# A change to a kernel

A Trainium2 kernel in raw Bass. Each change is traced through the code before it is run; then its result is given, and at the end why.

## The inputs

From the reference program:

~~~python
kernel_name = 'mk_gnn_preln_d4_gnn_r16_a83d61'
~~~

The reference program's inputs, by name, type and shape:

~~~text
x: float32 [3125, 128]
src: int32 [50000]
dst: int32 [50000]
edge_weight: float32 [50000]
L0_gnn_W0: float32 [128, 64]
L0_gnn_b0: float32 [64]
L0_gnn_W1: float32 [128, 64]
L0_gnn_b1: float32 [64]
L0_gnn_fc0: float32 [64, 1]
L0_gnn_bf0: float32 [1]
L0_gnn_fc1: float32 [64, 1]
L0_gnn_bf1: float32 [1]
L1_gnn_W_lin: float32 [128, 128]
L1_gnn_b_lin: float32 [128]
L1_gnn_W_att: float32 [256, 4]
L1_gnn_b_att: float32 [4]
L2_gnn_Wq1: float32 [128, 512]
L2_gnn_bq1: float32 [512]
L2_gnn_Wk1: float32 [128, 512]
L2_gnn_bk1: float32 [512]
L2_gnn_Wv1: float32 [128, 512]
L2_gnn_bv1: float32 [512]
L2_gnn_Ws1: float32 [128, 512]
L2_gnn_bs1: float32 [512]
L2_gnn_Wq2: float32 [512, 256]
L2_gnn_bq2: float32 [256]
L2_gnn_Wk2: float32 [512, 256]
L2_gnn_bk2: float32 [256]
L2_gnn_Wv2: float32 [512, 256]
L2_gnn_bv2: float32 [256]
L2_gnn_Ws2: float32 [512, 128]
L2_gnn_bs2: float32 [128]
L3_gnn_ln_gamma: float32 [128]
L3_gnn_ln_beta: float32 [128]
L3_gnn_W: float32 [128, 256]
L3_gnn_b: float32 [128]
~~~

## The kernel

This version passes the check below. Parts that the changes do not touch are left out, as marked.

~~~python
import concourse.bass as bass
from concourse import mybir
from contextlib import ExitStack
class Steps:
    def __init__(self, eng, sem, i, per, first=0):
        self.eng, self.sem, self.start, self.per, self.n = eng, sem, i * per + first, per, 0
    def did(self, ins):
        self.n += 1
        ins.then_inc(self.sem, 1)
    def link(self, ins):
        self.did(ins)
        self.eng.wait_ge(self.sem, self.start + self.n)
    def end(self):
        assert self.n == self.per, (self.n, self.per)
def gnn_stack(nc, a, out):
    f32, bf16, i32 = mybir.dt.float32, mybir.dt.bfloat16, mybir.dt.int32
    ALU, ACT, AX = mybir.AluOpType, mybir.ActivationFunctionType, mybir.AxisListType.X
    ds = bass.ds
    x_in, src_in, dst_in, w_in = a["x"], a["src"], a["dst"], a["edge_weight"]
    P, F = 128, 128
    N, E = x_in.shape[0], src_in.shape[0]
    NB = -(-N // P)
    NFULL = N // P
    NREST = N - NFULL * P
    NP = NB * P
    J = 400
    HU = 8
# ... lines 28 to 30 left out
    QU = 4
    S4 = 4
    U = S4 * HU
    G = -(-(E // P + NB) // U)
    T = G * U
    TQ = T // 4
# ... lines 37 to 51 left out
    with ctx:
        def sb(name, shape, dt=f32):
            return ctx.enter_context(nc.sbuf_tensor(name, shape, dt))
        def sem(name):
            return ctx.enter_context(nc.semaphore(name))
        def dram(name, shape, dt=f32):
            return nc.dram_tensor(name, shape, dt, kind="Internal").ap()
        RW = (3, 2)
# ... lines 60 to 76 left out
        rec = [sb("rec_s", [P, T, RW[0]]), sb("rec_d", [P, T, RW[1]])]
        blk = [sb("block_of_tile_s", [P, T], i32), sb("block_of_tile_d", [P, T], i32)]
        alpha = sb("alpha", [P, T, 4])
        ident = sb("ident", [P, P])
        iota_f = sb("iota_f", [P, P])
        pidx = sb("pidx", [P, 1])
# ... lines 83 to 85 left out
        zero_s = sb("zero_s", [P, P], bf16)
        def view(base, at, shape, dt=f32):
            n = 1
            for s in shape:
                n *= s
            words = n if dt in (f32, i32) else n // 2
            v = base[:, at:at + words]
            if dt != f32:
                v = v.bitcast(dt)
            if len(shape) == 2:
                v = v.rearrange("p (a b) -> p a b", a=shape[0])
            if len(shape) == 3:
                v = v.rearrange("p (a b c) -> p a b c", a=shape[0], b=shape[1])
            return v
        def carve(at, shape, dt=f32):
            return view(work, at, shape, dt)
        accf = acc[:, :, :].rearrange("p a b -> p (a b)")
        bigf = big[:, :, :].rearrange("p a b -> p (a b)")
        ring = carve(0, [U, F])
# ... lines 105 to 107 left out
        oh = carve(4480, [S4 * HU, P])
# ... lines 109 to 140 left out
        earlier = carve(7296, [2, HU * P], bf16)
# ... lines 142 to 159 left out
        flagT = bigf[:, t0 + T:t0 + 2 * T]
# ... lines 161 to 178 left out
        ones = bigf[:, o2 + 448:o2 + 448 + P]
# ... lines 180 to 189 left out
        idx_slot = sb("idx_slot", [P, U], i32)
# ... lines 191 to 196 stand in the diff
            return ohhi[:, s, :].rearrange("p (b k) -> p b k", k=HU)
        XR = 4 * P
        MASKS = 3076
        def masks(n):
            base, at = (accf, 0) if n < 2 else (bigf, 3 * NP)
# ... lines 202 to 207 left out
        keyS = accf[:, 9732:9732 + T]
        rows = accf[:, 10148:10148 + 12 * (TQ + 1)].rearrange("p (n r) -> p n r", n=12)
# ... lines 210 to 216 left out
        h_all, hn_all, msg_all = (accf[:, n * NP:(n + 1) * NP].rearrange("p (b f) -> p b f", f=F) for n in range(3))
# ... lines 218 to 221 left out
        ps = ctx.enter_context(nc.psum_tensor("ps", [P, 8, 512], f32))
        psf = ps[:, :, :].rearrange("p a b -> p (a b)")
# ... lines 224 to 229 stand in the diff
        node11 = sb("node11", [P, NB, 3, 4], bf16)
        sums = sb("sums", [P, NB, 4])
        tile_no = sb("tile_no", [P, 4])
        tile_cols = sb("tile_cols", [P, 3, 4])
        tmN = sb("tmN", [P, NB])
        rest = view(accf, 12000, [NB, 4])
# ... lines 236 to 284 left out
        brow = h2T[:, 128:384].rearrange("p (a b) -> p a b", a=2)
# ... lines 286 to 292 stand in the diff
        s_filled = sem("rec_dram_filled")
        s_sc = [sem(f"scattered{k}") for k in range(NS)]
        s_cp = sem("scatter_slots_filled")
        s_scd = sem("scatter_order_done")
        s_gate = sem("gate")
        s_rec = sem("rec_back")
        s_relf = sem("rel_compact")
        s_relp = sem("rel_transposed")
        s_rele = sem("rel_evac")
        s_relw = sem("rel_written")
        s_rows = [sem(f"rows_moved{k}") for k in range(S4)]
        s_rowsB = s_rows[0:2]
        s_relB = [sem("rel_rows0"), sem("rel_rows1")]
        s_dloB = s_rows[2:4]
        s_gath = [sem(f"gathered{k}") for k in range(S4)]
        s_out = sem("out_written")
        s_wt = sem("weights_loaded")
        s_wT = sem("weights_transposed")
        s_wTe = sem("weights_transposed_copied")
# ... lines 312 to 322 left out
        def ph(name):
            if name not in made:
                made[name] = sem(name)
            return made[name]
# ... lines 327 to 332 stand in the diff
        CLOSED = {"L0h1": 1, "L0h2": 2, "L1C": 3, "L2F": 4, "L3": 5}
# ... lines 334 to 346 left out
# ... lines 347 to 352 stand in the diff
# ... lines 353 to 360 left out
        def sm_turned_back(n, h, extras=False):
# ... lines 362 to 364 left out
        def half_no(i, h):
            return i * S4 + h
        def nth(name, i, h):
            return EARLIER.get(name, 0) * G * S4 + half_no(i, h)
        def sig(name, what):
            return ph(SHARED.get(name, name) + what)
# ... lines 371 to 378 stand in the diff
# ... lines 379 to 395 left out
        def each_half(eng, half):
            with eng.Fori(0, G) as i:
                for h in range(S4):
                    half(i, h)
        def ahead(eng, first, then):
            first(0, 0)
            with eng.Fori(0, G - 1) as i:
                for h in range(S4):
                    first(*((i, h + 1) if h < S4 - 1 else (i + 1, 0)))
                    then(i, h)
            for h in range(S4):
# ... lines 407 to 412 stand in the diff
        def _(sp):
            sp.wait_ge(s_pad, 1)
# ... lines 415 to 422 left out
            def key_rows(o):
                sp.wait_ge(ph("keyT_written"), 16 * o + 16)
                with sp.Fori(0, NG // 2) as i:
                    for s in (0, 1):
                        sp.wait_ge(ph("key_rows_used"), o * NG + i * 2 + s + 1)
# ... lines 428 to 434 stand in the diff
# ... lines 435 to 547 left out
                sp.dma_start(bl2[:, c:c + w], a[f"L2_gnn_b{nm}2"].partition_broadcast(P)).then_inc(ph("wl2"), 16)
# ... lines 549 to 555 stand in the diff
                for c in (0, QU):
# ... lines 557 to 559 left out
                    for k in range(QU):
                        sp.dma_start(ring[:, h * HU + c + k, :], rows_h2[:, ds(tiles[k] * F, F)]).then_inc(s_rows[h], 16)
# ... lines 562 to 567 left out
            def rel_row_l2d(i, h):
                sp.wait_ge(ph("rel_used"), rel_rounds["L2D"] * G * S4 + half_no(i, h) + 1)
# ... lines 570 to 598 left out
            for i in range(CH):
                sp.wait_ge(ph("node_filled"), FILLED["n3"] + i + 1)
                sp.dma_start(table_rows(t_h3, i), msg_all[:, i * CB:(i + 1) * CB, :]).then_inc(ph("node_rows"), 16)
# ... lines 602 to 605 left out
            sp.dma_start(out[NFULL * P:N, :], x[0:NREST, NFULL, :]).then_inc(s_out, 16)
            sp.wait_ge(s_out, 16 * CH + 16)
        @block.gpsimd
        def _(pool):
            nc.gpsimd.memset(ident[:, :], 0.0).then_inc(s_cst, 1)
            nc.gpsimd.memset(lower, 1.0).then_inc(s_cst, 1)
            nc.gpsimd.iota(iota_f[:, :], [[1, P]], base=0, channel_multiplier=0, allow_small_or_imprecise_dtypes=True).then_inc(s_cst, 1)
            nc.gpsimd.iota(pidx[:, :], [[0, 1]], base=0, channel_multiplier=1, allow_small_or_imprecise_dtypes=True).then_inc(s_cst, 1)
            nc.gpsimd.iota(bval, [[1, 26]], base=0, channel_multiplier=0, allow_small_or_imprecise_dtypes=True).then_inc(s_cst, 1)
# ... lines 615 to 621 stand in the diff
                                    base=0, pattern=[[-1, P]], channel_multiplier=1).then_inc(s_cst, 1)
            nc.gpsimd.affine_select(out=lower, in_=lower, compare_op=ALU.is_gt, fill=0.0,
                                    base=0, pattern=[[1, P]], channel_multiplier=-1).then_inc(s_cst, 1)
            def gate(s, n):
                pool.wait_ge(s, n)
                pool.sem_inc(s_gate, 1)
            def scatter(o):
                def slots(i, h, free):
# ... lines 630 to 636 left out
                    nc.gpsimd.tensor_copy(sc_idx[:, at], rowI[o][:, ds(j, HU)]).then_inc(s_cp, 1)
                    nc.gpsimd.tensor_copy(sc_rec[o][:, at, :], recE[o][:, ds(j, HU), :]).then_inc(s_cp, 1)
# ... lines 639 to 661 left out
            def gathers(name, o, table, width, landing, *ready):
                r = rounds[name]
                if name in RING and RING[name] == 0:
# ... lines 665 to 671 stand in the diff
                def fetch(h, ks):
                    for k in ks:
                        to = kv_slots(h)[:, k, :] if name == "L2D" else landing[:, h * HU + k, 0:width]
                        nc.gpsimd.indirect_dma_start(
                            to, None, table,
                            bass.IndirectOffsetOnAxis(ap=idx_slot[:, h * HU + k:h * HU + k + 1], axis=0)).then_inc(s_gath[h], 16)
                def half(i, h, nxt, again):
                    gate(ph("indices"), r * G * S4 + half_no(i, h) + 1)
                    if name in RING:
                        gate(ph("ring_free"), RING[name] + half_no(i, h) + 1)
                        if name == "L2A" and not (isinstance(i, int) and i == 0):
                            gate(s_rows[h], copied(i - 1, h))
                        if name == "L2D" and not (isinstance(i, int) and i == 0):
                            gate(s_rows[h], values_copied(i - 1, h))
                        if name == "L2D" and isinstance(i, int) and i == 0 and h >= 2:
                            gate(ph("n2b_evac"), NB + 2 + (h - 1) * HU)
                    elif not (isinstance(i, int) and i == 0):
                        gate(sig(name, "_product"), nth(name, i, h) + 1)
# ... lines 690 to 696 stand in the diff
                for h in range(S4):
                    half(0, h, (0, h + 1) if h < S4 - 1 else (1, 0), r > 0 or h == S4 - 1)
# ... lines 699 to 725 left out
            nc.gpsimd.tensor_tensor(picks[0:TQ, :, :], picks[0:TQ, :, :], passed[0:TQ, :, :], ALU.subtract).then_inc(ph("picks_made"), 1)
# ... lines 727 to 732 left out
            nc.gpsimd.memset(accf[:, 10148:11408], 0.0).then_inc(ph("L2C_zeroed"), 1)
# ... lines 734 to 739 left out
            gate(ph("sm_steps"), sm_step(1, "merged", 3))
            for at in (1028, 2052):
# ... lines 742 to 748 stand in the diff
            nc.gpsimd.memset(pw[:, 3, :], 0.0).then_inc(ph("L2C_zeroed"), 1)
            gate(ph("sm_back"), 4)
            gate(ph("extras_back"), 4)
            def spread(v, n):
                return v.unsqueeze(len(v.shape)).to_broadcast(list(v.shape) + [n])
            def one_hots_l2c(m, h, rel, weights, used):
# ... lines 755 to 758 left out
                nc.gpsimd.tensor_tensor(ohw[h].rearrange("p (k h j) -> p k h j", h=4, j=WN),
                                        in_window[:, s, :].rearrange("p (k j) -> p k j", j=WN).unsqueeze(2).to_broadcast([P, HU, 4, WN]),
                                        spread(weights, WN), ALU.mult).then_inc(ph("L2C_onehot"), 1)
# ... lines 762 to 767 left out
            for e in range(XH):
                at = slice(e * HU, (e + 1) * HU)
                one_hots_l2c(HALVES + e, e % S4, rel_x[:, at], alpha_x[:, at, :], True)
# ... lines 771 to 776 stand in the diff
            V = nc.vector
            flow = Steps(dve, ph("flow"), 0, 0)
# ... lines 779 to 785 left out
            link(V.memset(fill[1], 0.0))
# ... lines 787 to 793 stand in the diff
            link(V.tensor_scalar(padb[:, JM:JE], padb[:, JM:JE], flag0[:, 0:1], None, ALU.mult))
            link(V.tensor_copy(iota_s, iota_f[:, :]))
# ... lines 796 to 827 left out
            def count_tiles(o):
                with dve.Fori(0, NG // 2) as i:
                    for s in (0, 1):
                        dve.wait_ge(ph("counted"), o * NG + i * 2 + s + 1)
                        if o == 0:
                            at = ds(i * 2 * HU + s * HU, HU)
                            V.tensor_tensor(tile_innermost(s), lo16[:, at].unsqueeze(1).to_broadcast([P, P, HU]), iota16, ALU.is_equal)
                            V.tensor_tensor(high_innermost(s), hi16[:, at].unsqueeze(1).to_broadcast([P, NB, HU]), iota16[:, 0:NB, :],
                                            ALU.is_equal).then_inc(ph("tile_keys"), 1)
                        else:
                            V.tensor_tensor(ohlo[:, s * HU:(s + 1) * HU, :], bc(loF[o][:, ds(i * 2 * HU + s * HU, HU)], P),
                                            iota_s.unsqueeze(1).to_broadcast([P, HU, P]), ALU.is_equal)
                            high_one_hots(o, i, s).then_inc(ph("tile_keys"), 1)
# ... lines 841 to 850 stand in the diff
                link(V.tensor_tensor_scan(end_, til, til, 0.0, ALU.add, ALU.max))
                link(V.tensor_tensor(posf, end_, til, ALU.subtract))
# ... lines 853 to 872 left out
            def rows_of_edges(o):
# ... lines 874 to 889 left out
                def then(i, s):
                    g = o * NG + i * 2 + s
                    pos, posI = small[:, s, 8:16], small[:, s, 16:24].bitcast(i32)
                    low_, high_ = small[:, s, 24:32].bitcast(i32), small[:, s, 32:40].bitcast(i32)
                    v = lk[:, s, :].rearrange("p (k b) -> p k b", b=NB)
                    dve.wait_ge(ph("found"), g + 3)
                    place = Steps(dve, ph("place"), 0, 0)
                    place.start = g * 5
                    place.link(V.tensor_tensor(v, ps[:, 4 + s, 0:HU * NB].rearrange("p (k b) -> p k b", b=NB),
                                               ohhi[:, s, :].rearrange("p (k b) -> p k b", b=NB), ALU.mult))
                    dve.sem_inc(ph("found_used"), 1)
                    place.link(V.tensor_reduce(pos, v, AX, ALU.add))
                    place.link(V.tensor_tensor(posI, pos, padb[:, ds(i * 2 * HU + s * HU, HU)], ALU.add))
                    V.tensor_single_scalar(low_, posI, P - 1, ALU.bitwise_and)
                    V.tensor_single_scalar(high_, posI, 7, ALU.arith_shift_right).then_inc(ph("place"), 2)
                    dve.wait_ge(ph("place"), place.start + 5)
                    V.scalar_tensor_tensor(rowI[o][:, ds(i * 2 * HU + s * HU, HU)], low_, float(TP), high_, ALU.mult, ALU.add).then_inc(ph("rows_ready"), 1)
# ... lines 907 to 925 left out
                with dve.Fori(2 if o == 0 else 0, last) as i:
                    two_groups(i)
# ... lines 928 to 934 stand in the diff
# ... lines 935 to 942 left out
                s.link(V.tensor_tensor(to, xc, st[:, 40:40 + CB].unsqueeze(2).to_broadcast([P, CB, F]), ALU.mult))
# ... lines 944 to 952 stand in the diff
                        V.tensor_copy(pair, rec[o][:, tiles_of(i, h), 1:3]).then_inc(sig(name, "_weights"), 1)
                        dve.wait_ge(sig(name, "_weights"), m + 1)
                        for k in range(HU):
                            last = V.tensor_scalar(oh[:, h * HU + k, :], iota_p, pair[:, k, 0:1], pair[:, k, 1:2],
                                                   ALU.is_equal, ALU.mult)
                        last.then_inc(sig(name, "_onehot"), 1)
                    else:
                        one_hots(oh[:, h * HU:(h + 1) * HU, :], o, i, h, iota_p).then_inc(sig(name, "_onehot"), 1)
                each_half(dve, half)
            def records(o):
                dve.wait_ge(s_rec, 16 * (o + 1))
                V.tensor_copy(blk[o][:, :], mapI[o]).then_inc(s_relf, 1)
                V.tensor_copy(relF, rec[o][:, :, 1]).then_inc(s_relf, 1)
                dve.wait_ge(s_relf, o * 2 + 2)
                dve.sem_inc(ph("rel_ready"), 1)
# ... lines 968 to 973 left out
            with dve.Fori(0, CH) as i:
                s = Steps(dve, ph("node_dve"), i, NLN, DONE["n0"])
                dve.wait_ge(ph("node_turned"), TURNED["n0"] + i + 1)
                layer_norm(s, x[:, ds(i * CB, CB), :], lambda: dve.wait_ge(ph("node_root"), ROOTS["n0"] + i + 1))
# ... lines 978 to 1102 left out
            def windows_of_tiles():
# ... lines 1104 to 1110 stand in the diff
                link(V.tensor_single_scalar(endI, window_of[:, :], PER - 1, ALU.bitwise_or))
                link(V.tensor_copy(last, endI))
                link(V.tensor_tensor(last[:, 0:T - 1], window_of[:, 1:T], endI[:, 0:T - 1], ALU.min))
                link(V.tensor_tensor(gap, last, window_of[:, :], ALU.subtract))
# ... lines 1115 to 1124 stand in the diff
                shifted, shifted_x = extras_from.bitcast(i32), extras_to[0:1, 0:NX].bitcast(i32)
                link(V.tensor_single_scalar(shifted, window_of[:, :], 2, ALU.arith_shift_right))
# ... lines 1127 to 1130 left out
                for packed, strips in ((strips_of, window_of), (strips_x, window_x)):
# ... lines 1132 to 1138 stand in the diff
                link(V.tensor_scalar(keyS, blk[o][:, :], float(P), None, ALU.mult))
                link(V.tensor_tensor(keyS, keyS, rec[o][:, :, 1], ALU.add))
# ... lines 1141 to 1164 left out
            def softmax(n, H, show):
# ... lines 1166 to 1170 left out
                def spread(h):
                    link(V.tensor_tensor_scan(tot[0:R, h, back], brk[:, 1:XR + 1][:, back], run[0:R, h, back], -BIG, ALU.add, ALU.max))
# ... lines 1173 to 1333 left out
            def of_tiles(i, h):
# ... lines 1335 to 1452 left out
            def mix(i, h):
# ... lines 1454 to 1460 left out
                one_hots(ohv[:, s * HU:(s + 1) * HU, :], 1, i, h).then_inc(ph("L2F_onehot"), 1)
# ... lines 1462 to 1471 left out
            for i in range(CH):
                part = slice(i * CB, (i + 1) * CB)
                dve.wait_ge(ph("node_normed"), NORMED["n3b"] + (i + 1) * CB)
                link(V.tensor_tensor(hn_all[:, part, :], hn_all[:, part, :], rows3[:, 0:1, :].to_broadcast([P, CB, F]), ALU.mult))
                link(V.tensor_tensor(hn_all[:, part, :], hn_all[:, part, :], rows3[:, 1:2, :].to_broadcast([P, CB, F]), ALU.add))
# ... lines 1477 to 1482 stand in the diff
                dve.wait_ge(ph("node_mm"), MM["n3"] + i + 1)
                link(V.tensor_tensor(x[:, part, :], x[:, part, :],
                                     psf[:, 1024:1024 + CN].rearrange("p (b f) -> p b f", f=F), ALU.add))
# ... lines 1486 to 1491 stand in the diff
            dve.wait_ge(ph("closed"), CLOSED["L3"])
# ... lines 1493 to 1502 left out
        def _(act):
# ... lines 1504 to 1572 left out
            for n, bank in enumerate(BANKS):
                act.wait_ge(ph("node_turned"), TURNED["n1"] + n + 2)
                part = slice(bank[0] * P, (bank[-1] + 1) * P)
                A.activation(hT_all[:, part], psf[:, part], ACT.Copy).then_inc(ph("node_hT"), 1)
            def softmax_keys(n, H):
                act.wait_ge(ph("sm_keys_turned"), n + 1)
                A.activation(keyR[0:TQ, :], ps[0:TQ, 4, :], ACT.Copy).then_inc(ph("sm_keys_copied"), 1)
                act.wait_ge(ph("sm_ends_turned"), n + 1)
                A.activation(rows[0:H, 0, 0:TQ], ps[0:H, 5, 0:TQ], ACT.Copy)
# ... lines 1582 to 1588 stand in the diff
                    A.activation(pw[0:TQ, h, :], pw[0:TQ, h, :], ACT.Exp).then_inc(ph("sm_made"), 1)
                for h in range(H):
                    act.wait_ge(ph("sm_steps"), sm_step(n, "merged", h))
                    A.activation(tot[0:TQ, h, :], tot[0:TQ, h, :], ACT.Copy, bias=1e-16).then_inc(ph("sm_made"), 1)
                if not show:
                    for h in range(H):
                        act.wait_ge(ph("sm_returned"), sm_turned_back(n, h))
                        A.activation(alpha[:, :, h].rearrange("p (r q) -> p q r", q=4),
                                     ps[:, h, 0:T].rearrange("p (q r) -> p q r", q=4), ACT.Copy, scale=factor).then_inc(ph("sm_back"), 1)
                        if n == 1:
                            act.wait_ge(ph("sm_returned"), sm_turned_back(n, h, True))
                            A.activation(alpha_x[:, :, h], ps[:, 5 + 2 * (h % 2), 0:NX], ACT.Copy).then_inc(ph("extras_back"), 1)
            softmax_keys(0, 4)
            softmax(0, 4, True)
            act.wait_ge(s_relp, 3)
# ... lines 1604 to 1671 left out
            def scale_l2f(i, h):
# ... lines 1673 to 1676 left out
                for k in range(HU):
                    v = ring256[:, h * HU + k, 0:F]
                    A.activation(v, v, ACT.Copy, scale=relw[:, s, k, 1:2]).then_inc(ph("L2F_scaled"), 1)
# ... lines 1680 to 1685 left out
                norm("n3b", i, hn_all, ACT.Identity, h_all)
# ... lines 1687 to 1692 stand in the diff
        @block.tensor
        def _(pe):
            M = nc.tensor
            def count(o):
# ... lines 1697 to 1701 left out
                with pe.Fori(0, NG // 2) as i:
                    for s in (0, 1):
                        pe.wait_ge(ph("tile_keys"), o * NG + i * 2 + s + 1)
                        pe.wait_ge(ph("counts_kept"), o * NG + i * 2 + s + 1)
                        for k in range(HU):
# ... lines 1707 to 1709 left out
                                low, high = ohlo[:, s * HU + k, :], ohhi[:, s, k * NB:(k + 1) * NB]
# ... lines 1711 to 1721 stand in the diff
# ... lines 1722 to 1744 left out
                with pe.Fori(0, end) as i:
                    add_up(i, 1)
                    compare(i + 1, 0)
                    add_up(i + 1, 0)
# ... lines 1749 to 1755 stand in the diff
                    M.matmul(ps[:, bank, 0:w], zero_b[:, 0:P], zero_b[:, 0:w], start=True, stop=False)
# ... lines 1757 to 1760 left out
            def sweep_sums(name, o, width, degrees=False):
# ... lines 1762 to 1764 left out
                def half(i, h):
                    blocks = loaded_blocks(mybir.EngineType.PE, o, i, h)
# ... lines 1767 to 1772 stand in the diff
                            M.matmul(weights_sum[:, ds(b, 1)], oh[:, s, :], one_column[:, :], start=False, stop=False)
# ... lines 1774 to 1780 stand in the diff
            pe.sem_inc(ph("found_used"), 2)
# ... lines 1782 to 1877 left out
            def softmax_keys(n, H):
                pe.wait_ge(ph("sm_keys"), n + 1)
                for q in range(4):
# ... lines 1881 to 1887 stand in the diff
            def softmax(n, H, show):
                pe.wait_ge(ph("sm_scores"), n + 1)
                for h in range(H):
                    for q in range(4):
# ... lines 1892 to 1903 stand in the diff
                    M.transpose(ps[0:H, 5, 3 * P:3 * P + TQ], tot[0:TQ, 0:H, 0], ident[0:TQ, 0:TQ]).then_inc(ph("sm_row_ends"), 1)
                    pe.wait_ge(ph("sm_rows"), 4 * n + 2 * part + 2)
                    M.transpose(ps[0:TQ, 6, 0:H], rows[0:H, 10, 0:TQ], ident[0:H, 0:H])
                    M.transpose(ps[0:TQ, 6, 8:8 + H], rows[0:H, 11, 0:TQ], ident[0:H, 0:H]).then_inc(ph("sm_carried"), 1)
                    if n == 1 and part == 0:
                        pe.wait_ge(ph("picks_made"), 1)
                        for c, of in enumerate((lambda q: keyR[0:TQ, q * P:(q + 1) * P],
                                                lambda q: tile_cols[0:TQ, 2, q:q + 1].to_broadcast([TQ, P]),
# ... lines 1912 to 1918 stand in the diff
# ... lines 1919 to 1929 left out
            def look_up(name, i, h, blocks, one_hots):
                pe.wait_ge(ph("rel_used"), rel_rounds[name] * G * S4 + half_no(i, h) + 3)
                pe.wait_ge(ph(name + "_read"), half_no(i, h) + 1)
# ... lines 1933 to 1987 left out
            def queries_l2a(i, h):
# ... lines 1989 to 1992 left out
# ... lines 1993 to 1999 stand in the diff
# ... lines 2000 to 2096 left out
            for i in range(CH):
                pe.wait_ge(ph("n3_rows"), i + 1)
                turn_h("n3b", i, hn_all)
                pe.wait_ge(ph("node_hT"), HT["n3b"] + i + 1)
# ... lines 2101 to 2106 stand in the diff
                pe.wait_ge(ph("node_dve"), DONE["n4"] + (2 if i == 0 else CH))
# ... lines 2108 to 2142 left out
~~~

## The check

Each version is built for the chip and then run in the instruction-level simulator with its race detector on. The run must end, and the outputs must be finite and agree with the reference within bounds. A version can fail by a data race, a semaphore race, a deadlock, NaN or inf, wrong values, a read of memory that it has not written, or a refusal by the build. The simulator fills memory that was never written with NaN and refuses most reads of bytes that still belong to an earlier tile.

## Change 1, to the kernel above

~~~diff
--- before.py
+++ after.py
@@ -191,6 +191,19 @@
         node_pos = sb("node_pos", [P, NB], i32)
         deg = [sb("degree_out", [P, NB]), sb("degree_in", [P, NB])]
         dhiF = h2T[:, 512:512 + T]
+        PICKED = HU - 1
+        NPICK = G * S4
+        pick_table = view(bigf, 0, [NB, 3, F], bf16)
+        block_no = view(bigf, 4800, [NB, P], bf16)
+        pick_oh = [view(bigf, 6400 + 1600 * n, [NB, P], bf16) for n in range(2)]
+        pick_mixed = view(bigf, 9600, [P], bf16)
+        pick_rows = view(bigf, 9664, [2 * P], bf16)
+        ident16 = view(bigf, 9792, [P], bf16)
+        pick_low = bigf[:, 9856:9856 + NPICK]
+        pick_high = bigf[:, 9920:9920 + NPICK]
+        pick_int = bigf[:, 9984:9984 + NPICK].bitcast(i32)
+        pick_pair = view(bigf, 10048, [2 * P], bf16)
+        pick_rest = view(accf, 0, [NB, F])
         def tile_innermost(s):
             return ohlo[:, s * HU:(s + 1) * HU, :].rearrange("p k e -> p (k e)").rearrange("p (e k) -> p e k", k=HU)
         def high_innermost(s):
@@ -224,6 +237,8 @@
         iota_p = ps[:, 7, 0:P]
         weights_sum = ps[:, 6, P:P + NB]
         iota_s = ps[:, 6, 2 * P:3 * P]
+        pick_index = ps[:, 7, P:3 * P]
+        pick_values = ps[:, 7, 3 * P:4 * P]
         psum_blocks = psf[:, 0:NP].rearrange("p (b f) -> p b f", f=P)
         node1 = sb("node1", [P, NB, 16])
         node12 = sb("node12", [P, NB, 3, 4], bf16)
@@ -286,7 +301,6 @@
         bf_b = sb("bf_b", [P, 2])
         s_cst = sem("constants_ready")
         s_x = sem("x_loaded")
-        s_xz = sem("x_zeroed")
         s_key = sem("edges_loaded")
         s_w0 = sem("weights0_loaded")
         s_pad = sem("pads_set")
@@ -327,6 +341,7 @@
         rounds = {n: r for r, n in enumerate(("L0h1", "L0h2", "L1C", "L2A", "L2D", "L3"))}
         rel_rounds = {n: r for r, n in enumerate(("L1", "L1C", "L2A", "L2D"))}
         EARLIER = {"L0h2": 1, "L3": 2, "L2D": 1}
+        PICKS = {"L3": 0}
         SHARED = {"L0h1": "sum", "L0h2": "sum", "L3": "sum", "L2A": "dot", "L2D": "dot"}
         HALVES = G * S4
         RING = {"L1C": 0, "L2A": HALVES, "L2C": 2 * HALVES, "L2D": 3 * HALVES + XH, "L2F": 4 * HALVES + XH}
@@ -347,6 +362,7 @@
         FREE = {"n2": 1, "n2b": 2, "n3": 3}
         ROOTD = float(F) ** -0.5
         SORTED = {"keys_ready": 1, "degrees": 2, "bases": 3, "ends": 4}
+        SUMMED = {"degrees": 1, "prefix": 2, "map": 3}
         SENT = [NG // NS - (h == NS - 1) for h in range(NS)]
         VALUES = [2 * SENT[g] * HU * 16 + CB * 16 for g in range(NS)]
         assert NS == CH
@@ -371,8 +387,14 @@
         def credit(eng, name, what, n):
             if name not in EARLIER:
                 eng.sem_inc(sig(name, what), n)
+        def fetched(name):
+            return PICKED if name in PICKS else HU
+        def gathered_before(name):
+            return sum(G * fetched(n) * 16 for n in rounds if rounds[n] < rounds[name])
         def gathered(name, i):
-            return (rounds[name] * G + i + 1) * HU * 16
+            return gathered_before(name) + (i + 1) * fetched(name) * 16
+        def pick_no(name, i, h):
+            return PICKS[name] * HALVES + half_no(i, h)
         def copied(i, h):
             return (2 * (NG // 2) if h < 2 else 2 * G) * 16 + (i + 1) * 16
         def reloaded(i, h):
@@ -407,6 +429,25 @@
                 if h < S4 - 1:
                     first(G - 1, h + 1)
                 then(G - 1, h)
+        def two_ahead(eng, rows, pick, then=None):
+            def half(i, h):
+                last = isinstance(i, int) and i == G - 1
+                if not (last and h >= 2):
+                    rows(*((i, h + 2) if h < 2 else (i + 1, h - 2)))
+                if not (last and h == S4 - 1):
+                    pick(*((i, h + 1) if h < S4 - 1 else (i + 1, 0)))
+                if then is not None:
+                    then(i, h)
+            rows(0, 0)
+            rows(0, 1)
+            pick(0, 0)
+            for h in range(S4):
+                half(0, h)
+            with eng.Fori(1, G - 1) as i:
+                for h in range(S4):
+                    half(i, h)
+            for h in range(S4):
+                half(G - 1, h)
         def bases_of(i, s):
             return before_tile[:, :, ds(i * 2 * HU + s * HU, HU)].rearrange("p b k -> p k b")
         @block.sync
@@ -428,7 +469,7 @@
                         at = ds(i * 2 * HU + s * HU, HU)
                         sp.dma_start(loB[:, s, :], loT_dram[o][at, :].rearrange("t e -> (t e)").partition_broadcast(P)).then_inc(s_rowsB[s], 16)
             key_rows_out(0)
-            sp.wait_ge(s_xz, 1)
+            sp.wait_ge(s_pad, 2)
             sp.dma_start(x[:, 0:NFULL, :], x_in[0:NFULL * P, :].rearrange("(b p) f -> p b f", p=P)).then_inc(s_x, 16)
             sp.dma_start(x[0:NREST, NFULL, :], x_in[NFULL * P:N, :]).then_inc(s_x, 16)
             sp.dma_start(w01[:, 0:64], a["L0_gnn_W0"]).then_inc(s_w0, 16)
@@ -549,7 +590,7 @@
             with sp.Fori(1, G) as i:
                 for h in range(S4):
                     rows_in(i, h)
-            sp.wait_ge(ph("extras_known"), 1)
+            sp.wait_ge(ph("extras"), 2)
             for e in range(XH):
                 h = e % S4
                 sp.wait_ge(ph("ring_free"), RING["L2C"] + HALVES + e + 1)
@@ -615,7 +656,7 @@
             nc.gpsimd.iota(iotaT, [[1, T]], base=0, channel_multiplier=0, allow_small_or_imprecise_dtypes=True).then_inc(s_cst, 1)
             nc.gpsimd.iota(padb[:, JM:JE], [[1, HU]], base=T * P - EP * HU, channel_multiplier=HU, allow_small_or_imprecise_dtypes=True).then_inc(s_cst, 1)
             nc.gpsimd.memset(one_column[:, :], 1.0)
-            nc.gpsimd.iota(tile_no[:, :], [[1, 4]], base=0, channel_multiplier=4, allow_small_or_imprecise_dtypes=True).then_inc(ph("tile_numbers"), 1)
+            nc.gpsimd.iota(tile_no[:, :], [[1, 4]], base=0, channel_multiplier=4, allow_small_or_imprecise_dtypes=True)
             nc.gpsimd.memset(ones, 1.0).then_inc(s_cst, 1)
             pool.wait_ge(s_cst, 8)
             nc.gpsimd.affine_select(out=ident[:, :], in_=ident[:, :], compare_op=ALU.not_equal, fill=1.0,
@@ -665,7 +706,7 @@
                     pool.sem_inc(ph("ring_free"), S4)
                 def slots(i, h, again):
                     if again:
-                        pool.wait_ge(s_gath[h], (r * G + i) * HU * 16)
+                        pool.wait_ge(s_gath[h], gathered_before(name) + i * fetched(name) * 16)
                         pool.sem_inc(s_gate, 1)
                     nc.gpsimd.tensor_copy(idx_slot[:, h * HU:(h + 1) * HU],
                                           rec[o][:, tiles_of(i, h), 0].bitcast(i32)).then_inc(ph("indices"), 1)
@@ -690,7 +731,7 @@
                     fetch(h, range(0, QU))
                     if nxt:
                         slots(*nxt, again)
-                    fetch(h, range(QU, HU))
+                    fetch(h, range(QU, fetched(name)))
                 slots(0, 0, r > 0)
                 for stored, n in ready:
                     gate(stored, n)
@@ -742,7 +783,7 @@
                 nc.gpsimd.memset(accf[:, at:at + 512], 0.0)
             gate(ph("sm_weights"), 4)
             nc.gpsimd.memset(tot[:, 3, :], 0.0)
-            gate(ph("extras_known"), 1)
+            gate(ph("extras"), 2)
             for at, end in ((9732, 10148), (11408, NB * 512)):
                 nc.gpsimd.memset(accf[:, at:end], 0.0)
             gate(ph("sm_returned"), sm_turned_back(1, 3, True))
@@ -771,6 +812,9 @@
             gathers("L2D", 1, t_kv, 512, None, (ph("node_rows"), ROWS["n2b"] + 16 * CH))
             for h in range(2):
                 weights_of(2, h)
+            gate(ph("sm_back"), 6)
+            nc.gpsimd.iota(block_no, [[1, NB], [0, P]], base=1, channel_multiplier=0, allow_small_or_imprecise_dtypes=True)
+            nc.gpsimd.memset(pick_rows, 0.0).then_inc(s_cst, 1)
             gathers("L3", 1, t_h3, F, ring, (ph("node_rows"), ROWS["n3"] + 16 * CH))
         @block.vector
         def _(dve):
@@ -787,7 +831,7 @@
             V.memset(bv4[:, :, :], 0.0)
             V.memset(fill[0].rearrange("p (t w) -> p t w", w=RW[0])[:, :, 1], -1.0)
             V.memset(fill[1].rearrange("p (t w) -> p t w", w=RW[1])[:, :, 1], -1.0).then_inc(s_pad, 1)
-            V.memset(x[:, NFULL, :], 0.0).then_inc(s_xz, 1)
+            V.memset(x[:, NFULL, :], 0.0).then_inc(s_pad, 1)
             link(V.memset(zero_s[:, :], 0.0))
             dve.wait_ge(s_cst, 10)
             link(V.tensor_scalar(flag0, pidx[:, 0:1], float(EP), None, ALU.is_ge))
@@ -841,10 +885,10 @@
                 if o == 0:
                     dve.wait_ge(s_key, 64)
                 records_of_edges(o)
-                dve.wait_ge(ph("degrees_summed"), o + 1)
+                dve.wait_ge(ph("sort_sums"), SUMMED["degrees"] + o * 3)
                 link(V.tensor_copy(deg[o][:, :], ps[:, 1, 0:NB]))
                 dve.sem_inc(ph("sort_steps"), 1)
-                dve.wait_ge(ph("prefix"), o + 1)
+                dve.wait_ge(ph("sort_sums"), SUMMED["prefix"] + o * 3)
                 link(V.tensor_scalar(tilI, ps[:, 7, 0:NB], float(P - 1), None, ALU.add))
                 link(V.tensor_single_scalar(tilI, tilI, 7, ALU.arith_shift_right))
                 link(V.tensor_copy(til, tilI))
@@ -928,7 +972,7 @@
                 mask(last, 1)
                 then(last, 0)
                 then(last, 1)
-                dve.wait_ge(ph("map_ready"), o + 1)
+                dve.wait_ge(ph("sort_sums"), SUMMED["map"] + o * 3)
                 link(V.tensor_scalar(mapI[o], ps[:, 7, 0:T], float(NB - 1), None, ALU.min))
                 dve.sem_inc(ph("map_kept"), 1)
             def layer_norm(s, xin, root_ready, to=hs):
@@ -944,9 +988,33 @@
             def one_hots(out_t, o, i, h, iota=iota_f[:, :]):
                 return V.tensor_tensor(out_t, rec[o][:, tiles_of(i, h), 1:2].to_broadcast([P, HU, P]),
                                        iota.unsqueeze(1).to_broadcast([P, HU, P]), ALU.is_equal)
+            def pick_one_hot(name, i, h):
+                p = pick_no(name, i, h)
+                dve.wait_ge(ph("pick_spread"), p + 1)
+                V.scalar_tensor_tensor(pick_mixed, pick_pair[:, 0:P], pidx[:, 0:1], pick_pair[:, P:2 * P],
+                                       ALU.is_equal, ALU.mult).then_inc(ph("pick_onehot"), 1)
+                dve.wait_ge(ph("pick_onehot"), p * 2 + 1)
+                if not (isinstance(p, int) and p < 2):
+                    dve.wait_ge(ph("picked"), p - 1)
+                V.tensor_tensor(pick_oh[h % 2], pick_mixed.unsqueeze(1).to_broadcast([P, NB, P]), block_no,
+                                ALU.is_equal).then_inc(ph("pick_onehot"), 1)
+            def pick_indices(o):
+                of_tiles = rec[o][:, :, 0].bitcast(i32).rearrange("p (m k) -> p m k", k=HU)[:, :, PICKED]
+                link(V.tensor_single_scalar(pick_int, of_tiles, P - 1, ALU.bitwise_and))
+                link(V.tensor_copy(pick_low, pick_int))
+                link(V.tensor_single_scalar(pick_int, of_tiles, 7, ALU.arith_shift_right))
+                link(V.tensor_scalar(pick_high, pick_int, 1.0, None, ALU.add))
+                dve.sem_inc(ph("rel_ready"), 1)
+            def pick_parts(values, rest):
+                link(V.tensor_copy(pick_table[:, :, 0, :], values))
+                link(V.tensor_tensor(rest, values, pick_table[:, :, 0, :], ALU.subtract))
+                link(V.tensor_copy(pick_table[:, :, 1, :], rest))
+                link(V.tensor_tensor(pick_table[:, :, 2, :], rest, pick_table[:, :, 1, :], ALU.subtract))
             def sweep_one_hots(name, o, weighted):
                 def half(i, h):
                     m = nth(name, i, h)
+                    if name in PICKS:
+                        pick_one_hot(name, i, h)
                     dve.wait_ge(sig(name, "_product"), m + 1)
                     if weighted:
                         pair = relw[:, h % 2, :, h // 2 * 2:h // 2 * 2 + 2]
@@ -1104,7 +1172,7 @@
                 first_key = ps[:, 6, 0:T]
                 gap, last = accf[:, 3076:3076 + T], accf[:, 3508:3508 + T]
                 keyI, endI = (accf[:, 3940 + 432 * n:3940 + 432 * n + T].bitcast(i32) for n in range(2))
-                dve.wait_ge(ph("first_keys"), 1)
+                dve.wait_ge(ph("tile_tables"), 1)
                 link(V.tensor_scalar(gap, first_key, 0.0, 1.0e6 + 1.0 + (P - WN), ALU.is_lt, ALU.mult))
                 link(V.tensor_tensor(keyI, first_key, gap, ALU.add))
                 link(V.tensor_single_scalar(window_of[:, :], keyI, 5, ALU.arith_shift_right))
@@ -1115,10 +1183,10 @@
                 link(V.tensor_tensor_scan(extras_to, gap, gap, 0.0, ALU.add, ALU.max))
                 link(V.tensor_tensor(extras_from, extras_to, gap, ALU.subtract))
                 link(V.scalar_tensor_tensor(window_less_extra, window_of[:, :], 1.0, extras_from, ALU.add, ALU.subtract))
-                dve.sem_inc(ph("extras_counted"), 1)
+                dve.sem_inc(ph("extras"), 1)
             def window_tables():
                 link(V.scalar_tensor_tensor(rel_w, window_of[:, :], float(-WN), keyS, ALU.mult, ALU.add))
-                dve.wait_ge(ph("extra_rows"), 1)
+                dve.wait_ge(ph("tile_tables"), 3)
                 link(V.tensor_tensor(window_f, ps[:, 4, NX:2 * NX], extra_no, ALU.add))
                 link(V.tensor_scalar(window_f, window_f, float(NWIN - 1), None, ALU.min))
                 link(V.scalar_tensor_tensor(rel_x, window_f, float(-WN), ps[:, 4, 0:NX], ALU.mult, ALU.add))
@@ -1132,7 +1200,7 @@
                     pairs = strips[0:1, :].rearrange("p (t q) -> p t q", q=2)
                     link(V.scalar_tensor_tensor(packed[0:1, :], pairs[:, :, 1], float(STRIP), pairs[:, :, 0], ALU.mult, ALU.add))
                 link(V.tensor_copy(tile_x[0:1, :], ps[0:1, 4, 2 * NX:3 * NX]))
-                dve.sem_inc(ph("extras_known"), 1)
+                dve.sem_inc(ph("extras"), 1)
             def softmax_keys(n, o, H):
                 R = TQ
                 keep, brk, lead, notlead, trail, nottrail = masks(n)
@@ -1477,6 +1545,9 @@
                 dve.sem_inc(ph("n3_rows"), 1)
                 link(V.tensor_tensor(msg_all[:, part, :], hn_all[:, part, :], bc(sums[:, part, 2], F), ALU.mult))
                 dve.sem_inc(ph("node_filled"), 1)
+            dve.wait_ge(s_cst, 11)
+            V.tensor_copy(ident16, ident[:, :])
+            pick_indices(1)
             link(V.tensor_tensor(x[:, :, :], x[:, :, :], rows3[:, 2:3, :].to_broadcast([P, NB, F]), ALU.add))
             for i in range(CH):
                 part = slice(i * CB, (i + 1) * CB)
@@ -1486,6 +1557,7 @@
                 dve.sem_inc(ph("n3_rows"), 1)
             link(V.memset(zero_b, 0.0))
             link(V.tensor_copy(iota_p, iota_f[:, :]))
+            pick_parts(msg_all, pick_rest)
             dve.sem_inc(ph("stage_free"), 1)
             dve.sem_inc(ph("sums_zero"), 1)
             sweep_one_hots("L3", 1, False)
@@ -1582,7 +1654,7 @@
                 A.activation(rows[0:H, 1, 0:TQ], ps[0:H, 5, P:P + TQ], ACT.Copy).then_inc(ph("sm_ends_copied"), 1)
             def softmax(n, H, show, factor=1.0):
                 if n == 1:
-                    act.wait_ge(ph("tile_cols_turned"), 1)
+                    act.wait_ge(ph("tile_tables"), 2)
                     A.activation(tile_cols[0:TQ, :, :].rearrange("p c q -> p (c q)"), ps[0:TQ, 4, 0:12], ACT.Copy).then_inc(ph("tile_cols_kept"), 1)
                 for h in range(H):
                     act.wait_ge(ph("sm_steps"), sm_step(n, "shifted", h))
@@ -1687,6 +1759,24 @@
             for i in range(CH):
                 act.wait_ge(ph("node_turned"), TURNED["n3"] + i + 2)
                 A.activation(h2T[:, i * CN:(i + 1) * CN], psf[:, 0:CN], ACT.Copy).then_inc(ph("node_hT"), 1)
+            def keep_pick_rows():
+                act.wait_ge(s_relp, 4)
+                A.activation(pick_rows[0:NPICK, :], pick_index[0:NPICK, :], ACT.Copy).then_inc(s_rele, 1)
+            def keep_picked(name):
+                def half(i, h):
+                    p = pick_no(name, i, h)
+                    act.wait_ge(ph("picked"), p + 1)
+                    act.wait_ge(sig(name, "_product"), nth(name, i, h) + 1)
+                    A.activation(ring[:, h * HU + PICKED, :], pick_values, ACT.Copy).then_inc(ph("pick_kept"), 1)
+                def spread(i, h):
+                    p = pick_no(name, i, h)
+                    act.wait_ge(ph("pick_indexed"), p + 1)
+                    if not (isinstance(p, int) and p == 0):
+                        act.wait_ge(ph("pick_onehot"), p * 2 - 1)
+                    A.activation(pick_pair, pick_index, ACT.Copy).then_inc(ph("pick_spread"), 1)
+                two_ahead(act, spread, half)
+            keep_pick_rows()
+            keep_picked("L3")
             for i in range(CH):
                 act.wait_ge(ph("node_turned"), TURNED["n4"] + i + 2)
                 A.activation(h2T[:, i * CN:(i + 1) * CN], psf[:, 2048 * (i % 2):2048 * (i % 2) + CN], ACT.Copy).then_inc(ph("node_hT"), 1)
@@ -1711,11 +1801,11 @@
                             M.matmul(ps[:, 1, 0:NB], low, high, start=False, stop=False)
                             last = M.matmul(ps[:, 4 + s, k * NB:(k + 1) * NB], low, high, start=True, stop=True)
                         last.then_inc(ph("counted"), 1)
-                M.matmul(ps[:, 1, 0:NB], zero_s[:, :], zero_s[:, 0:NB], start=False, stop=True).then_inc(ph("degrees_summed"), 1)
+                M.matmul(ps[:, 1, 0:NB], zero_s[:, :], zero_s[:, 0:NB], start=False, stop=True).then_inc(ph("sort_sums"), 1)
                 pe.wait_ge(ph("sort_steps"), SORTED["degrees"] + o * 4)
                 pe.wait_ge(ph("keyT_copied"), o + 1)
                 M.matmul(ps[:, 6, 0:NB], lower, deg[o][:, :], start=True, stop=True)
-                M.matmul(ps[:, 7, 0:NB], ones, deg[o][:, :], start=True, stop=True).then_inc(ph("prefix"), 1)
+                M.matmul(ps[:, 7, 0:NB], ones, deg[o][:, :], start=True, stop=True).then_inc(ph("sort_sums"), 1)
             def find(o):
                 def compare(i, s):
                     g = o * NG + i * 2 + s
@@ -1749,7 +1839,7 @@
                     compare(i + 1, 1)
                 add_up(end, 1)
                 pe.wait_ge(ph("sort_steps"), SORTED["ends"] + o * 4)
-                M.matmul(ps[:, 7, 0:T], ones[0:NB, :], flagT[0:NB, :], start=True, stop=True).then_inc(ph("map_ready"), 1)
+                M.matmul(ps[:, 7, 0:T], ones[0:NB, :], flagT[0:NB, :], start=True, stop=True).then_inc(ph("sort_sums"), 1)
             def open_sums(banks, zero_b=zero_b):
                 for bank in range(banks):
                     w = 512 if bank < 6 else 2 * P
@@ -1767,6 +1857,8 @@
                     pe.wait_ge(sig(name, "_onehot"), nth(name, i, h) + 1)
                     pe.wait_ge(s_gath[h], gathered(name, i))
                     for k in range(HU):
+                        if k == PICKED and name in PICKS:
+                            pe.wait_ge(ph("pick_kept"), pick_no(name, i, h) + 1)
                         b = blocks[k]
                         s = h * HU + k
                         if degrees:
@@ -1774,7 +1866,27 @@
                         ins = M.matmul(psum_blocks[:, ds(b, 1), 0:width], oh[:, s, :], ring[:, h * HU + k, 0:width].unsqueeze(1),
                                        start=False, stop=False)
                     ins.then_inc(product, 1)
-                each_half(pe, half)
+                def index_rows(i, h):
+                    p = pick_no(name, i, h)
+                    if not (isinstance(p, int) and p == 0):
+                        pe.wait_ge(ph("pick_spread"), p)
+                    M.matmul(pick_index, ident16[:, ds(half_no(i, h), 1)].to_broadcast([P, P]), pick_rows,
+                             start=True, stop=True).then_inc(ph("pick_indexed"), 1)
+                def pick(i, h):
+                    p = pick_no(name, i, h)
+                    pe.wait_ge(ph("pick_onehot"), p * 2 + 2)
+                    if not (isinstance(p, int) and p == 0):
+                        pe.wait_ge(ph("pick_kept"), p)
+                    for b in range(NB):
+                        for c in range(3):
+                            last = M.matmul(pick_values[:, 0:width], pick_oh[h % 2][:, b, :], pick_table[:, b, c, 0:width],
+                                            start=b == 0 and c == 0, stop=b == NB - 1 and c == 2)
+                    last.then_inc(ph("picked"), 1)
+                if name in PICKS:
+                    pe.wait_ge(s_rele, 4)
+                    two_ahead(pe, index_rows, pick, half)
+                else:
+                    each_half(pe, half)
                 close_sums(7).then_inc(ph("closed"), 1)
             pe.wait_ge(s_cst, 10)
             pe.sem_inc(ph("counted"), 2)
@@ -1881,7 +1993,7 @@
                     last = M.transpose(ps[0:TQ, 4, q * P:(q + 1) * P], keyS.rearrange("p (r q) -> p r q", q=4)[:, :, q], ident[:, :])
                 last.then_inc(ph("sm_keys_turned"), 1)
                 if n == 1:
-                    M.matmul(ps[:, 6, 0:T], ident[:, 0:1].to_broadcast([P, P]), keyS, start=True, stop=True).then_inc(ph("first_keys"), 1)
+                    M.matmul(ps[:, 6, 0:T], ident[:, 0:1].to_broadcast([P, P]), keyS, start=True, stop=True).then_inc(ph("tile_tables"), 1)
                 pe.wait_ge(ph("sm_keys_copied"), n + 1)
                 M.transpose(ps[0:H, 5, 0:TQ], keyR[0:TQ, 0:1].to_broadcast([TQ, H]), ident[0:TQ, 0:TQ])
                 M.transpose(ps[0:H, 5, P:P + TQ], keyR[0:TQ, XR - 1:XR].to_broadcast([TQ, H]), ident[0:TQ, 0:TQ]).then_inc(ph("sm_ends_turned"), 1)
@@ -1892,12 +2004,12 @@
                         last = M.transpose(ps[0:TQ, h, q * P:(q + 1) * P], alpha[:, :, h].rearrange("p (r q) -> p r q", q=4)[:, :, q], ident[:, :])
                     last.then_inc(ph("sm_turned"), 1)
                 if n == 1:
-                    pe.wait_ge(ph("extras_counted"), 1)
+                    pe.wait_ge(ph("extras"), 1)
                     for c, row in enumerate((extras_from, extras_to, window_less_extra)):
                         for q in range(4):
                             last = M.transpose(ps[0:TQ, 4, c * 4 + q:c * 4 + q + 1], row[0:1, :].rearrange("p (r q) -> p r q", q=4)[:, :, q],
                                                ident[0:1, 0:1])
-                    last.then_inc(ph("tile_cols_turned"), 1)
+                    last.then_inc(ph("tile_tables"), 1)
                 for part in (0, 1):
                     pe.wait_ge(ph("sm_rows"), 4 * n + 2 * part + 1)
                     M.transpose(ps[0:H, 5, 2 * P:2 * P + TQ], tot[0:TQ, 0:H, XR - 1], ident[0:TQ, 0:TQ])
@@ -1912,7 +2024,7 @@
                                                 lambda q: tile_no[0:TQ, q:q + 1].to_broadcast([TQ, P]))):
                             for q in range(4):
                                 last = M.matmul(ps[:, 4, c * NX:(c + 1) * NX], of(q), picks[0:TQ, q, :], start=q == 0, stop=q == 3)
-                        last.then_inc(ph("extra_rows"), 1)
+                        last.then_inc(ph("tile_tables"), 1)
                 if not show:
                     for h in range(H):
                         pe.wait_ge(ph("sm_weights"), (0, 0, 4)[n] + h + 1)
@@ -1993,7 +2105,7 @@
                 for k in range(HU):
                     if h * HU + k == 4:
                         pe.wait_ge(ph("sm_ends_copied"), 2)
-                        pe.wait_ge(ph("extras_counted"), 1)
+                        pe.wait_ge(ph("extras"), 1)
                     pe.wait_ge(sig("L2A", "_multiplied"), m * HU + k + (5 if h * HU + k < 4 else 2))
                     M.matmul(q_bank(h, k).unsqueeze(1), ohT[:, s, k * P:(k + 1) * P], big[:, ds(blocks[k], 1), :],
                              start=True, stop=True).then_inc(sig("L2A", "_q"), 1)
@@ -2101,6 +2213,9 @@
                 if i:
                     pe.wait_ge(ph("n3_rows"), CH + i)
                 by_block(w3T[:, 0, :], h2T[:, i * CN:(i + 1) * CN]).then_inc(ph("node_mm"), 1)
+            pe.wait_ge(ph("rel_ready"), 3)
+            M.transpose(pick_index[0:NPICK, 0:P], pick_low, ident[:, :])
+            M.transpose(pick_index[0:NPICK, P:2 * P], pick_high, ident[:, :]).then_inc(s_relp, 1)
             pe.wait_ge(ph("sums_zero"), 4)
             sweep_sums("L3", 1, F)
             def turn_sums(i):
~~~

### Trace

1. The hunks, in order.
- 191: new views in `bigf`: `pick_table` at 0, `block_no` 4800, `pick_oh` 6400 and 8000, `pick_mixed` 9600, `pick_rows` 9664, `ident16` 9792, `pick_low/high/int` 9856 to 9984, `pick_pair` 10048; `pick_rest` in `accf` at 0.
- 224: `pick_index`, `pick_values` in PSUM bank 7.
- 286, 428, 787: `s_xz` folded into `s_pad`.
- 327 to 407: `PICKS`, `SUMMED`, `fetched`, `gathered_before`, `pick_no`, `two_ahead`.
- 549, 742, 1115, 1132, 1892, 1993: `extras_counted`, `extras_known` become `extras`.
- 615: increment of `tile_numbers` dropped.
- 665, 690: L3 gathers 7 rows per half.
- 771: Pool iota `block_no`, memset `pick_rows`, one `s_cst` increment.
- 841, 928, 1711, 1749: three semaphores become `sort_sums`.
- 944, 1477, 1486: DVE pick functions, `ident16`, their calls.
- 1104, 1115, 1582, 1881, 1892, 1912: three semaphores become `tile_tables`.
- 1687: ACT `keep_pick_rows`, `keep_picked`.
- 1767, 1774, 2101: PE `index_rows`, `pick`, two transposes.

2. Sizes. The offsets give NB = 25: the table is 25·3·128/2 = 4800 words, `block_no` 1600. `keyS` spans 9732 to 10148, so T = 416, G = 13, NPICK = 52, within the 64-word spacing. The views are disjoint and end at 10176. The size of `big` is left out.

3. Merged semaphores. `s_pad`: both increments come from consecutive DVE memsets; SP waits for 1, then 2. The Trainium skill, "PSUM — Partial Sum Buffer", gives VectorE queues as strict FIFO and matmuls as completing in program order. `sort_sums`: PE gives 1, 2, 3 for o = 0 and 4, 5, 6 for o = 1, provided `count(o)`, `find(o)` alternate; the calls are left out, but `SORTED[...] + o * 4` has that order. `extras`: both are DVE `sem_inc` after links, counted 1 then 2. `tile_tables`: first keys 1, columns 2, extra rows 3, in PE order for n = 1. All match.

4. `tile_no` now has no increment of its own. The next memset increments `s_cst`, and PE waits `s_cst` 10 before reading it. A wait on `tile_numbers` in an unseen line would have been in the diff or never existed. The neighbouring `one_column` memset is covered by the same count.

5. Gather counts. `gathered_before("L3")` = 5·13·8·16 = 8320, equal to the old r·G·HU·16. Each L3 half fetches k 0 to 3 and 4 to 6: 112 per half, and `gathered` = 8320 + 112(i+1). `slots` waits 8320 + 112·i. Closed.

6. `s_cst` 11: eight increments, two affine selects, then the new memset. `s_relp` 4, `s_rele` 4, `rel_ready` 3: ACT earlier waits `s_relp` 3 and `records` runs twice, which fits; the other increments are left out.

7. Pipeline, PE order: rows0, rows1, pick0, then per half p: rows(p+2), pick(p+1), sum(p). ACT: spread0, spread1, keep0, then spread(p+2), keep(p+1). DVE: pick_one_hot(p), wait product, one-hot(p). Start: rows0, spread0, mixed0 (count 1), oh0 (2); rows1 waits spread 1; spread1 waits count 1; pick0 waits 2. keep0 waits `picked` 1 and `sum_product` ≥ m0+1 with m0 = 2·52 = 104. DVE waits the same value for its first one-hot, so the credit is S4 = 4 halves: the value starts at 108.

8. Middle, p = 20. rows22 waits spread 22 (spread21); spread21 waits mixed20; pick21 waits oh21, count 44. DVE reaches pick_one_hot(21) after one-hot(20), which needs product ≥ m0+21, sum(16). pick_one_hot(21) needs spread21 and `picked` 20. ACT spread21 follows keep19, needing pick19 and sum(15). All earlier in PE order; no cycle. End: rows(51) is issued at half 49, pick(51) at half 50. Inside `Fori(1, …)` `p - 1` and `p * 2 - 1` stay positive.

9. Buffer reuse. `pick_pair`: spread p waits count 2p−1, mixed(p−1) done. `pick_oh[h % 2]`: `picked` p−1 means pick(p−2) done. `ring` slot 7: keep(p) waits sum(p−4); sum waits `pick_kept` p+1. `pick_mixed`: mixed(p+1) overwrites what oh(p) read; between them stand DVE's product wait and one-hot(p), with no wait for count 2p+2. The wait on `pick_spread` p+2: spread(p+1) waits only count 2p+1, and follows keep(p−1), so it knows pick(p−1) only. This is a same-engine write after read in FIFO order, unguarded by a semaphore. Similarly `count_tiles` has unlinked neighbours only on different buffers. A possible report, not certain.

10. Does bank 7 see two engines at once? It holds `iota_p` (columns 0 to 127), `pick_index` (128 to 383), `pick_values` (384 to 511), all 128 partitions. In L3, `one_hots(..., iota_p)` has DVE read `ps[:, 7, 0:P]` each half. PE now writes the same bank in `index_rows` and `pick`. One-hot(0) waits only the credited product. PE pick0 waits count 2, oh0, the DVE instruction directly before one-hot(0). So the 75 matmuls of pick0 write bank 7 while DVE's one-hot(0) reads bank 7. Nothing orders them: PE waits `sum_onehot` only in sum(0), after pick0, rows2 and pick1.

11. ACT likewise. After pick0 PE issues rows2, waiting spread 2 only, while keep0 reads `pick_values` in bank 7. pick(p+1) waits `pick_kept` p+1 but runs while spread(p+2) reads `pick_index`, released by rows(p+2) just before. The same skill page states that any two of TensorE, ScalarE and VectorE on one bank and quadrant at once raise a collision, even on disjoint columns. Before the change the printed sums write banks 0 to 6 (NP = 3200 columns) and leave bank 7 to DVE alone. The conflict recurs in each of 52 halves.

12. Accumulation bits. rows uses start and stop in one matmul; pick's group of 75 is contiguous on PE, so no start falls inside it. Clearing bits leaves `iota_p` data intact. `weights_sum` and the sums sit in other banks.

13. Operands. Moving N = 256 and 128, bf16 against bf16. The stationary broadcast with step 0 has a precedent in fp32; with a register offset `ds(half_no)` in bf16 the Trainium skill does not say. `pick_rows` is zeroed on all partitions, rows 0 to 51 then written; `ident16` column p < 52 selects a written row. Values ≤ 127 and ≤ 25 are exact in bf16. The two-byte iota of `block_no` is allowed by its flag. ACT writes go to SBUF.

14. Ordering of setup. `pick_rows` memset reaches ACT through `s_cst` 11, `rel_ready` 3, `s_relp` 4. `ident16` precedes linked DVE steps. `pick_rest` overlays `h_all`; its last readers precede `node_mm`. `msg_all` is only read. Whether `bigf` is free after `sm_back` 6 rests on lines left out. The transposes into bank 7 are unordered against DVE's `tensor_copy(iota_p, ...)`: PE issues them after the last `by_block`, whose `node_mm` increment releases DVE's last add, and ACT's `keep_pick_rows` then reads bank 7 as DVE nears that write.

15. Weighing. Counts close and no cycle appears. The unordered sharing of bank 7 among PE, ACT and DVE holds on every schedule from the first L3 half; the `pick_mixed` reuse and a build refusal of the stationary operand are only possible. The forecast is a data race as a PSUM bank conflict.

Verdict before the run: it fails with a data race (chance of passing: 17 in 100).

### Result

The version failed with a data race.

~~~text
PsumBankConflict: PSUM bank conflict (core 0): DVE WRITE(ps) and the earlier PE WRITE(ps) both use PSUM bank 7, partitions 0-31, and nothing orders them: the earlier instruction is PE instruction #12487 and engine DVE is only synchronized with PE instructions through #12485.
Prior Instruction I-20267 :  PE Matmult out=[dt.float32@ps_set+3840:[[4096, 52], [1, 128]]] in=[dt.float32@ident_set:[[128, 128], [1, 128]], dt.float32@big_set+9920:[[12800, 128], [1, 52]]] start_tensor_calc=True stop_tensor_calc=True is_transpose=True tile_size=(128, 64) tile_position=(0, 0)  update:S[rel_transposed]++1
Current Instruction I-11869 : DVE TensorCopy wait:S[flow]>=603 out=[dt.float32@ps_set+3584:[[4096, 128], [1, 128]]] in=[dt.float32@iota_f_set:[[128, 128], [1, 128]]]  update:S[flow]++1
  F
~~~

## Trying a fix

Step 14 found this pair: DVE's TensorCopy I-11869 into iota_p against PE transpose I-20267, #12487, in bank 7. Steps 10 and 11 name its siblings. DVE must leave bank 7, and PE and ACT must alternate there. Step 9's pick_mixed reuse gets a wait too.

~~~diff
--- before.py
+++ after.py
@@ -992,4 +992,6 @@
                 p = pick_no(name, i, h)
                 dve.wait_ge(ph("pick_spread"), p + 1)
+                if not (isinstance(p, int) and p == 0):
+                    dve.wait_ge(ph("pick_onehot"), p * 2)
                 V.scalar_tensor_tensor(pick_mixed, pick_pair[:, 0:P], pidx[:, 0:1], pick_pair[:, P:2 * P],
                                        ALU.is_equal, ALU.mult).then_inc(ph("pick_onehot"), 1)
@@ -1026,5 +1028,6 @@
                         last.then_inc(sig(name, "_onehot"), 1)
                     else:
-                        one_hots(oh[:, h * HU:(h + 1) * HU, :], o, i, h, iota_p).then_inc(sig(name, "_onehot"), 1)
+                        one_hots(oh[:, h * HU:(h + 1) * HU, :], o, i, h,
+                                 iota_f[:, :] if name in PICKS else iota_p).then_inc(sig(name, "_onehot"), 1)
                 each_half(dve, half)
             def records(o):
@@ -1557,5 +1560,4 @@
                 dve.sem_inc(ph("n3_rows"), 1)
             link(V.memset(zero_b, 0.0))
-            link(V.tensor_copy(iota_p, iota_f[:, :]))
             pick_parts(msg_all, pick_rest)
             dve.sem_inc(ph("stage_free"), 1)
@@ -1871,4 +1873,6 @@
                     if not (isinstance(p, int) and p == 0):
                         pe.wait_ge(ph("pick_spread"), p)
+                    if not (isinstance(p, int) and p < 2):
+                        pe.wait_ge(ph("pick_kept"), p - 1)
                     M.matmul(pick_index, ident16[:, ds(half_no(i, h), 1)].to_broadcast([P, P]), pick_rows,
                              start=True, stop=True).then_inc(ph("pick_indexed"), 1)
@@ -1876,4 +1880,5 @@
                     p = pick_no(name, i, h)
                     pe.wait_ge(ph("pick_onehot"), p * 2 + 2)
+                    pe.wait_ge(ph("pick_spread"), min(p + 2, HALVES) if isinstance(p, int) else p + 2)
                     if not (isinstance(p, int) and p == 0):
                         pe.wait_ge(ph("pick_kept"), p)
~~~

With iota_f, DVE no longer touches bank 7 in L3. index_rows(p) now follows keep(p-2), and pick(p) follows spread(p+1), capped at 52 for the last half. Each awaited ACT read needs only PE work issued earlier, so no cycle appears. The remaining risks are the stationary broadcast, values, and reuse of big and accf against left-out lines. These were hidden by the first fault, but the bank order itself closes. Chance of passing: 72 in 100.

The patched version stopped with an error in the simulator.

~~~text
ValueError: sem-ge-reg wait on semaphore #241 (picked) compares with register DVE_tmp_11896 = -1, which the hardware reads as unsigned 4294967295. A wait value must be between 0 and 2147483647.
~~~

### A second try, on top of the first

The run shows the PSUM conflict of the first try is no longer reported; another fault that it hid now shows. The message names semaphore picked and DVE register DVE_tmp_11896 = -1. pick_one_hot waits picked for p - 1, and its guard skips this only where p is a Python int below 2. sweep_one_hots calls half through each_half, whose Fori starts at 0, so i is a register value and the guard never skips. With i = 0 and h = 0, p = 0 and the wait value is -1; h = 1 gives 0, which is legal. The change's wait line set this off. The repair can issue round 0 with Python ints and start the loop at 1 for a name in PICKS. PE and ACT already do this in two_ahead, where the smallest looped p - 1 is positive, so only the DVE sweep has the slip.

~~~diff
--- before.py
+++ after.py
@@ -1030,5 +1030,12 @@
                         one_hots(oh[:, h * HU:(h + 1) * HU, :], o, i, h,
                                  iota_f[:, :] if name in PICKS else iota_p).then_inc(sig(name, "_onehot"), 1)
-                each_half(dve, half)
+                if name in PICKS:
+                    for h in range(S4):
+                        half(0, h)
+                    with dve.Fori(1, G) as i:
+                        for h in range(S4):
+                            half(i, h)
+                else:
+                    each_half(dve, half)
             def records(o):
                 dve.wait_ge(s_rec, 16 * (o + 1))
~~~

Round 0 now has integer p from 0 to 3, so the wait on picked is left out for p 0 and 1, and from p = 4 the register value is at least 3. All 52 halves are still issued once, in order, so no count moves. The first L3 halves now run for the first time: a left-out line may still conflict over big or accf, or the broadcast index rows may give wrong values. Chance of passing: 73 in 100.

The patched version passed the check.

The last try passed: the integer round 0 removes the negative wait, and with the first patch the check reports nothing; it was not run on a chip. The patch cures both faults. It gives up the overlap of ACT's reads in bank 7 with PE's next writes there. The first forecast's "only PE work" is false: `spread` also waits on `pick_onehot`, DVE work. No run tested the added `pick_mixed` wait alone, so its need is unproven.

## Why change 1 failed

The deciding rule is in the Trainium skill, "PSUM — Partial Sum Buffer": two engines on one bank and quadrant at once collide, even on disjoint columns. In the original kernel the two transposes did not exist, and PE went on to wait for `sums_zero` 4, which DVE raises after the copy. In the failing version they signal only `s_relp`, for which ACT waits, and that gives DVE no order.

The second fault has its rule in the message: a wait value held in a register must lie between 0 and 2147483647. A Python test such as `isinstance(p, int)` is decided when the kernel is built, so inside a `Fori` of more than one iteration it cannot leave out the wait for the first iteration. That iteration can be peeled, as here, or the semaphore can be raised in advance and every wait value on it raised by the same amount.

On a chip (not run) an overlap would raise the collision error and could drop the DVE write; whether the two overlap depends on timing.

The trace in hindsight. Step 14 named the reported pair. Step 15 misplaced the start: "from the first L3 half" is too late, since the first conflict comes in the setup, before `sweep_sums("L3", 1, F)`. The conflicts of steps 10 and 11 and the `pick_mixed` doubt of step 9 were not reached in the first run. The patched version takes DVE's read out of bank 7 and orders the accesses of PE and ACT there and the `pick_mixed` reuse.

Step 8 checked `p - 1` inside `Fori(1, …)`, but DVE's sweep used `each_half`, whose loop starts at 0; the second run stopped there. The build accepted the `ident16` operand, and the pass bears out its values in the simulator. The first message gives 52 for NPICK and 12800 words for `big`, above 10176. Steps 3, 4, 6 and 14 rested partly on left-out lines, and the credit of 4 in step 7 was inferred; the pass found no fault in them.

To carry over. When a change puts new PSUM views into free columns of a bank already in use, list every access to that bank by engine and 32-partition quadrant, setup instructions included, and find a semaphore chain between each pair on different engines that shares a quadrant. Rank the unordered pairs by program position, earliest first. Then evaluate each computed wait value at the first iteration of the loop that each engine really runs.
